# Windowed and cross attention followed by a top-two mixture of experts

A Trainium2 kernel in raw Bass, and a series of changes to it. Each change is traced through the code, then its result is given.

Sixteen attention units, eight batches in each of two layers, are walked in the order of `PLAN` by five engine programs inside one `nc.Block()`, and an expert stage follows. For each unit the tensor engine computes the scores twice: `N` puts queries on partitions in the two `nat` banks so that the vector engine can take negated row maxima into `negm`, and `T_` puts keys on partitions in the two `byk` banks with the negated maxima added through `MR` = 3 extra contraction rows. Masks enter PSUM as a product of `identb` with a mask tile that the Pool engine builds at the start, except `mq1`, which the vector engine's `N` applies in this version. The scalar engine applies `Exp`, and `PV` multiplies by `vone`, whose columns of ones give the sums that `Y1` divides by. Semaphores such as `nat_full`, `nat_free` and `masks_ready` order the engines, and `link` adds a wait on an engine's own preceding instruction where it is used.

## The inputs

The reference program's inputs, by name, type and shape:

~~~text
x: float32 [8, 256, 256]
ctx_1024: float32 [8, 256, 256]
L0_attn_Wqkv: float32 [768, 256]
L0_attn_bqkv: float32 [768]
L0_attn_Wo: float32 [256, 256]
L0_attn_bo: float32 [256]
L0_xattn_Wq: float32 [256, 256]
L0_xattn_bq: float32 [256]
L0_xattn_Wk: float32 [256, 256]
L0_xattn_bk: float32 [256]
L0_xattn_Wv: float32 [256, 256]
L0_xattn_bv: float32 [256]
L0_xattn_gamma: float32 [256]
L0_xattn_beta: float32 [256]
L0_ffn_w_router: float32 [256, 8]
L0_ffn_wi: float32 [8, 256, 1024]
L0_ffn_wo: float32 [8, 1024, 256]
~~~

## The kernel

This version passes the check below. Parts that the changes do not touch are left out, as marked.

~~~python
from contextlib import ExitStack
import concourse.bass as bass
from concourse import mybir
F32 = mybir.dt.float32
BF16 = mybir.dt.bfloat16
U32 = mybir.dt.uint32
ALU = mybir.AluOpType
ACT = mybir.ActivationFunctionType
AX = mybir.AxisListType.X
P = 128
B, T, D = 8, 256, 256
H, HD, WIN = 16, 16, 64
C = D // P
HC = H // C
QT = T // P
NT = B * QT
G = H // 4
Q_SLOTS = (0, 1, 0, 1, 2, 0)
K_SLOTS = (0, 0, 1, 1, 0, 2)
SIDE = len(Q_SLOTS) * 16
KR = 6 * HD
MR = 3
KEYS0 = {"s": 192, "c": 256}
JOBS = 3 * G
E, TOPK, CAP, F = 8, 2, 160, 1024
GROUPS = 2
GB = B // GROUPS
GT = NT // GROUPS
FC = F // P
REST = CAP - P
ZW = 2 * D // 8
NG = E * TOPK * GT
ROW = D + 4
TOKENS = NT * P
NO_TOKEN = 1e9
ID, GATE, ID4 = D, D + 1, D + 2
BAD = 4096.0
NEG = -3.0e38
EPS = 1e-5
UNITS = [("s", 0), ("s", 1), ("s", 2), ("s", 3), ("c", 0), ("s", 4), ("c", 1), ("s", 5), ("c", 2), ("s", 6), ("c", 3), ("s", 7),
         ("c", 4), ("c", 5), ("c", 6), ("c", 7)]
UNIT_OF = {u: k for k, u in enumerate(UNITS)}
PAIRS = 4
TOK = 3
X1S = 4
WSLOTS = 4
XES = 5
X_SLOT = (0, 1, 2, 3, 0, 1, 2, 0)
X_TURN = (1, 1, 1, 1, 2, 2, 2, 3)
X_BEFORE = {4: 0, 5: 1, 6: 2, 7: 4}
LOADS = ((-20, 0), (-17.3, 1), (-16, 2), (-5, 3), (-4, 4), (2, 5), (6, 6), (14, 7), (22, 8), (26, 9))
PASSES = [(e, 0) for e in range(E)] + [(e, 1) for e in reversed(range(E))]
def first_slot(k):
    return JOBS * k + (2 if k >= 4 else 0)
def in_order():
    plan = []
    def add(slot, name, k, n=0):
        plan.append((slot, len(plan), name, k, n))
    for k, (layer, b) in enumerate(UNITS):
# ... lines 60 to 86 left out
        add(n0 + 32.9, "YB", k)
    for at, i in LOADS:
        add(at, "LD", i)
    for n in range(GROUPS):
        end = first_slot(UNIT_OF[("c", (n + 1) * GB - 1)]) + 41
        for at, name in ((0, "GA"), (1, "GP"), (2, "GC"), (3, "GD")):
            add(end + at, name, n)
        for i in range(TOPK * GT):
            add(end + 3.1 + 0.75 * i, "GS", n, i)
# ... lines 96 to 112 left out
    for c in range(GB):
        add(begin[E] + 4.2 + 0.1 * c, "FL", 0, c)
        for at, name in ((2.6, "FM"), (2.8, "FR"), (4.5, "FF"), (4.6, "FN"), (4.9, "FS")):
            add(begin[E + 1 + c] + at, name, 0, c)
        add(begin[-1] + 1.6 + 0.01 * c, "FL", 1, c)
        for at, name in ((0, "FM"), (0.1, "FR"), (1.3, "FF"), (1.4, "FN"), (1.5, "FS")):
            add(begin[-1] + 2 + c + at, name, 1, c)
    return [seg[2:] for seg in sorted(plan)]
PLAN = in_order()
WORK_SEGS = ("QS", "KS", "VS", "KC", "XC", "QC", "VC", "FQ", "XR", "RT", "MT", "YA", "YB", "Y2", "WO", "GP", "XT", "H0", "H1", "H2", "EY")
WB = 3
WORK_TURN = {seg[0:2]: (i % WB, i // WB) for i, seg in enumerate(seg for seg in PLAN if seg[0] in WORK_SEGS)}
def weights_of(i):
    e = i if i < E else 2 * WSLOTS + 3 - i
    return e, e % WSLOTS
def weight_turn(e, n):
    return 1 if e < WSLOTS and n == 0 else 2 if e >= WSLOTS else 3
def attention_and_experts(nc: bass.Bass, a, out):
    with ExitStack() as ctx:
        def sb(name, shape, dt=F32):
            return ctx.enter_context(nc.sbuf_tensor(name, shape, dt))
        def sem(name):
            return ctx.enter_context(nc.semaphore(name))
        def sems(name, n):
            return [sem(f"{name}{i}") for i in range(n)]
        work = [ctx.enter_context(nc.psum_tensor(f"work{i}", [P, 512], F32)) for i in range(WB)]
        nat = [ctx.enter_context(nc.psum_tensor(f"nat{i}", [P, 512], F32)) for i in range(2)]
        byk = [ctx.enter_context(nc.psum_tensor(f"byk{i}", [P, 512], F32)) for i in range(2)]
        pv = ctx.enter_context(nc.psum_tensor("pv", [P, 512], F32))
        ident = sb("ident", [P, P])
        identb = sb("identb", [P, P], BF16)
        causal_q = sb("causal_q", [P, 1, P], BF16)
        window_q = sb("window_q", [P, 1, P], BF16)
        window_q1 = sb("window_q1", [P, 1, 192], BF16)
        causal_k = sb("causal_k", [P, 1, P], BF16)
        window_k0 = sb("window_k0", [P, 1, 192], BF16)
        window_k1 = sb("window_k1", [P, 1, P], BF16)
        mq0 = {"s": window_q, "c": causal_q}
        causal_q1 = sb("causal_q1", [P, 1, 256], BF16)
        after_mask = sb("after_mask", [P, 2, 2, 256], BF16)
        mq1 = {"s": window_q1, "c": causal_q1}
        mk0 = {"s": window_k0, "c": causal_k}
        mk1 = {"s": window_k1, "c": causal_k}
        ws = sb("ws", [P, C, 3 * D])
        woT = sb("woT", [P, C, D])
        wc = {n: sb(f"w{n}_c", [P, C, D]) for n in "qkv"}
        bias = sb("bias", [P, 4 * C])
        rows = sb("rows", [P, 5, D])
        bv = {"s": rows[:, 0, :], "c": rows[:, 1, :]}
        bo, gamma, beta = (rows[:, i, :] for i in (2, 3, 4))
        wr = sb("wr", [P, C, 8])
        xres = sb("xres", [P, NT, ROW])
        xT = sb("xT", [P, TOK, C, T])
        cT = sb("cT", [P, TOK, C, T])
        fq = sb("fq", [P, X1S, C, T])
        fk = sb("fk", [P, C, T])
        resq = sb("resq", [P, C, T])
        res_sk = sb("res_sk", [P, C, T])
        resk = sb("resk", [P, C, T])
        parts = {k: sb(f"parts_{k}", [P, 2, 3, C, T], BF16) for k in "qk"}
        PAIR_U = H * T
        arena = sb("arena", [P, PAIRS * PAIR_U])
        stack = {}
        for i in range(PAIRS):
            for n, side in enumerate("qk"):
                at = i * PAIR_U + n * PAIR_U // 2
                stack[side, i] = arena[:, at:at + PAIR_U // 2].bitcast(BF16).rearrange("p (h t) -> p h t", h=H)
        vone = {layer: sb(f"v_{layer}", [P, 2, QT, H, 32]) for layer in "sc"}
        negm = sb("negm", [P, 2, QT, H])
        rm = sb("rm", [P, QT, H])
        mp = sb("mp", [P, 2, QT, P], BF16)
# ... lines 184 to 220 left out
        def flat(tile, names):
            return tile[tuple([slice(None)] * len(tile.shape))].rearrange(f"p {names} -> p ({names})")
        no_rows = flat(fq, "s c t")[:, X1S * C * T - 4 * ROW:]
        wi, wo = [], []
# ... lines 225 to 237 left out
        x_dram = nc.dram_tensor("expert_x", [E * GROUPS * CAP, ROW], F32).ap()
        y_dram = nc.dram_tensor("token_y", [TOKENS + P + P // 4, D], F32).ap()
# ... lines 240 to 267 left out
        def wait(eng, semaphore, value):
            if value > 0:
                eng.wait_ge(semaphore, value)
        def computed(eng, name, k):
            b, n = WORK_TURN[name, k]
            eng.wait_ge(work_full[b], n + 1)
            return work[b]
        def emptied(eng, name, k):
            b, n = WORK_TURN[name, k]
            eng.wait_ge(work_free[b], n + 1)
        def released(name, k):
            return work_free[WORK_TURN[name, k][0]]
        def last_t(eng, k):
            eng.wait_ge(byk_full[(JOBS - 1) % 2], (JOBS * k + JOBS - 1) // 2 + 1)
        def walk(handlers):
            for name, k, n in PLAN:
                f = handlers.get(name)
                if f is not None:
                    layer, b = UNITS[k]
                    f(k, n, layer, b)
        def x_T(b):
            return xT[:, X_SLOT[b], :, :] if X_SLOT[b] < TOK else cT[:, TOK - 1, :, :]
        block = ctx.enter_context(nc.Block())
        @block.sync
        def _(sp):
# ... lines 293 to 295 left out
            def LX(k, n, layer, b):
                computed(sp, "VS", UNIT_OF["s", X_BEFORE[b]])
                sp.dma_start(x_T(b), a["x_T"][b]).then_inc(x_in[X_SLOT[b]], 16)
            def LC(k, n, layer, b):
                if b == 2:
                    computed(sp, "VS", UNIT_OF["s", 3])
                else:
                    computed(sp, "VC", UNIT_OF["c", b - TOK])
                sp.dma_start(cT[:, b % TOK, :, :], a["ctx_T"][b]).then_inc(c_in[b % TOK], 16)
# ... lines 305 to 311 left out
            def side_q(k, n, layer, b):
                stack_side("q", k)
            def side_k(k, n, layer, b):
                stack_side("k", k)
                if k < PAIRS:
                    if k == 0:
                        sp.wait_ge(pool_cols, 1)
                    sp.dma_start(stack["k", k][KR:KR + MR, :, :].rearrange("p h t -> p (h t)").rearrange("p (a b) -> p a b", b=P),
                                 onesb[0:MR, :].unsqueeze(1).broadcast_to([MR, H * T // P, P])).then_inc(ones_in[k], 16)
            def MT(k, n, layer, b):
                emptied(sp, "MT", k)
                for i in range(MR):
                    sp.dma_start(stack["q", k % PAIRS][KR + i:KR + i + 1, :, :], mT[i * H:(i + 1) * H, k % 2, :])\
                        .then_inc(m_rows[k % 2], 16)
# ... lines 326 to 345 left out
            def XS(k, n, layer, b):
                sp.wait_ge(x2_ready, b + 1)
                sp.dma_start(y_v[:, b * QT:(b + 1) * QT, :], xres[:, b * QT:(b + 1) * QT, 0:D]).then_inc(x2_stored, 16)
            def FL(n, c, layer, _):
                b = n * GB + c
                if c == 0:
                    for i in range(2):
                        sp.wait_ge(y_stored[i], 32 * (E // 2) * (n + 1))
                sp.dma_start(xres[:, b * QT:(b + 1) * QT, 0:D], y_v[:, b * QT:(b + 1) * QT, :]).then_inc(got_in[c], 16)
            def FS(n, c, layer, _):
                b = n * GB + c
                sp.wait_ge(out_ready, b + 1)
                sp.dma_start(out_v[:, b * QT:(b + 1) * QT, :], xres[:, b * QT:(b + 1) * QT, 0:D]).then_inc(out_stored, 16)
            walk({"LX": LX, "LC": LC, "SQ": side_q, "SC": side_q, "SK": side_k, "CK": side_k, "MT": MT, "EL": EL, "XS": XS, "FL": FL, "FS": FS})
            sp.wait_ge(out_stored, 16 * B)
        @block.tensor
        def _(pe):
            def work_job(name, k, emit):
                b, n = WORK_TURN[name, k]
                wait(pe, work_free[b], n)
                emit(work[b]).then_inc(work_full[b], 1)
            def transposes(bank, srcs):
                for i, src in enumerate(srcs):
                    last = nc.tensor.transpose(bank[:, i * P:(i + 1) * P], src, ident[:, :])
                return last
            def by_feature(bank, w, m0, tokens):
                for m in range(C):
                    for c in range(C):
                        last = nc.tensor.matmul(bank[:, m * T:(m + 1) * T], w[:, c, m0 + m * P:m0 + (m + 1) * P], tokens[:, c, :],
                                                start=(c == 0), stop=(c == C - 1))
                return last
            def by_token(bank, w, n0, tokens):
                for t in range(QT):
                    for c in range(C):
                        last = nc.tensor.matmul(bank[:, t * D:(t + 1) * D], tokens[:, c, t * P:(t + 1) * P], w[:, c, n0:n0 + D],
                                                start=(c == 0), stop=(c == C - 1))
                return last
            def QS(k, n, layer, b):
                if b == 0:
                    pe.wait_ge(ws_in, 16)
                pe.wait_ge(x_in[X_SLOT[b]], 16 * X_TURN[b])
                work_job("QS", k, lambda bank: by_feature(bank, ws, 0, x_T(b)))
            def KS(k, n, layer, b):
                work_job("KS", k, lambda bank: by_feature(bank, ws, D, x_T(b)))
            def VS(k, n, layer, b):
                if b == 0:
                    pe.wait_ge(w_s_v_in, 16)
                work_job("VS", k, lambda bank: by_token(bank, ws, 2 * D, x_T(b)))
            def KC(k, n, layer, b):
                if b == 0:
                    pe.wait_ge(wc_in["k"], 16)
                pe.wait_ge(c_in[b % TOK], 16 * (b // TOK + 1))
                work_job("KC", k, lambda bank: by_feature(bank, wc["k"], 0, cT[:, b % TOK, :, :]))
            def VC(k, n, layer, b):
                if b == 0:
                    pe.wait_ge(wc_in["v"], 16)
                work_job("VC", k, lambda bank: by_token(bank, wc["v"], 0, cT[:, b % TOK, :, :]))
            def XC(k, n, layer, b):
                pe.wait_ge(x1_ready, b + 1)
                work_job("XC", k, lambda bank: transposes(
                    bank, [x1[:, b % X1S, t, c * P:(c + 1) * P] for c in range(C) for t in range(QT)]))
            def QC(k, n, layer, b):
                if b == 0:
                    pe.wait_ge(wc_in["q"], 16)
                emptied(pe, "XC", k)
                work_job("QC", k, lambda bank: by_feature(bank, wc["q"], 0, x1_T))
            def bank_scores(bank, mask, heads, w, at, emit_pair):
                if mask is not None:
                    mw = mask.shape[2]
                    nc.tensor.matmul(bank[:, 0:heads * w].rearrange("p (h t) -> p h t", t=w)[:, :, at:at + mw], identb[:, :],
                                     mask[:, :, :].broadcast_to([P, heads, mw]), start=True, stop=False, skip_group_check=True)
                for i in range(heads):
                    lhsT, rhs = emit_pair(i)
                    last = nc.tensor.matmul(bank[:, i * w:(i + 1) * w], lhsT, rhs, start=(mask is None and i == 0), stop=(i == heads - 1),
                                            skip_group_check=True)
                return last
            def N(k, j, layer, b):
                q, ks = stack["q", k % PAIRS], stack["k", k % PAIRS]
                if j == 0:
                    if k == 0:
                        pe.wait_ge(masks_ready, 1)
                    pe.wait_ge(stacked["q"][k % PAIRS], SIDE * (k // PAIRS + 1))
                    pe.wait_ge(stacked["k"][k % PAIRS], SIDE * (k // PAIRS + 1))
                job = JOBS * k + j
                wait(pe, nat_free[job % 2], job // 2)
                g, i = divmod(j, 3)
                bank = nat[job % 2]
                if i == 0:
                    h0 = 4 * g
                    last = bank_scores(bank, mq0[layer], 4, P, 0, lambda h: (q[0:KR, h0 + h, 0:P], ks[0:KR, h0 + h, 0:P]))
                else:
                    h0, w = 4 * g + 2 * (i - 1), KEYS0[layer]
                    last = bank_scores(bank, None, 2, w, 0,
                                       lambda h: (q[0:KR, h0 + h, P:T], ks[0:KR, h0 + h, T - w:T]))
                last.then_inc(nat_full[job % 2], 1)
            def MT(k, n, layer, b):
                pe.wait_ge(mp_ready, k + 1)
                def emit(bank):
                    o = bank[:, :].bitcast(BF16)
                    for t in range(QT):
                        last = nc.tensor.transpose(o[:, t * P:(t + 1) * P], mp[:, k % 2, t, :], identb[:, :])
                    return last
                work_job("MT", k, emit)
            def T_(k, j, layer, b):
                q, ks = stack["q", k % PAIRS], stack["k", k % PAIRS]
                if j == 0:
                    pe.wait_ge(m_rows[k % 2], 16 * MR * (k // 2 + 1))
                    if k < PAIRS:
                        pe.wait_ge(ones_in[k], 16)
                job = JOBS * k + j
                wait(pe, exp_ready, job - 1)
                g, i = divmod(j, 3)
                bank = byk[job % 2]
                if i < 2:
                    h0, w = 4 * g + 2 * i, KEYS0[layer]
                    last = bank_scores(bank, mk0[layer], 2, w, 0, lambda h: (ks[0:KR + MR, h0 + h, 0:P], q[0:KR + MR, h0 + h, 0:w]))
                else:
                    h0 = 4 * g
                    last = bank_scores(bank, mk1[layer], 4, P, 0, lambda h: (ks[0:KR + MR, h0 + h, P:T], q[0:KR + MR, h0 + h, P:T]))
                last.then_inc(byk_full[job % 2], 1)
            def PV(k, g, layer, b):
                pe.wait_ge(exp_ready, JOBS * k + 3 * g + 3)
# ... lines 468 to 475 left out
                for kt in range(QT):
                    for j in range(4):
                        cols, src = ((0, KEYS0[layer]), (0, KEYS0[layer])) if kt == 0 else ((P, T), (256, 384))
                        last = nc.tensor.matmul(pv[32 * j:32 * j + 32, o + cols[0]:o + cols[1]], vone[layer][:, b % 2, kt, 4 * g + j, :],
                                                probs[:, g % 2, j, src[0]:src[1]], start=(kt == 0), stop=(kt == QT - 1),
                                                skip_group_check=True)
                last.then_inc(pv_full, 1)
            def Y1(name, t):
                def handle(k, n, layer, b):
                    pe.wait_ge(yT_ready, 2 * (k + 1))
                    work_job(name, k, lambda bank: transposes(bank, [yT[:, g, t * P:(t + 1) * P] for g in range(G)]))
                return handle
            def FQ(k, n, layer, b):
                work_job("FQ", k, lambda bank: transposes(
                    bank, [fq[:, b % X1S, c, t * P:(t + 1) * P] for t in range(QT) for c in range(C)]))
            def Y2(k, n, layer, b):
                pe.wait_ge(ynat_ready, b + 1)
                work_job("Y2", k, lambda bank: transposes(
                    bank, [ynat["s"][:, t, c * P:(c + 1) * P] for c in range(C) for t in range(QT)]))
            def WO(k, n, layer, b):
                if b == 0:
                    pe.wait_ge(w_s_o_in, 16)
                emptied(pe, "Y2", k)
                work_job("WO", k, lambda bank: by_token(bank, woT, 0, yn_T))
            def XR(k, n, layer, b):
                pe.wait_ge(x2_ready, b + 1)
                work_job("XR", k, lambda bank: transposes(
                    bank, [xres[:, b * QT + t, c * P:(c + 1) * P] for c in range(C) for t in range(QT)]))
# ... lines 504 to 514 left out
            def GP(n, _, layer, b):
                pe.wait_ge(pool_consts, 1)
                pe.wait_ge(choice_ready, n + 1)
                def emit(bank):
                    nc.tensor.matmul(bank[:, 0:NG], tri[:, :], choice[:, n, :], start=True, stop=True)
                    return nc.tensor.matmul(bank[:, NG:2 * NG], onesb[:, :], choice[:, n, :], start=False, stop=True, skip_group_check=True)
                work_job("GP", n, emit)
# ... lines 522 to 564 left out
        def _(act):
            nc.scalar.preload_act_table_set("natural_log_exp_and_others")
            def two(bank):
                return bank[:, :].rearrange("p (a b) -> p a b", a=2)
            def biased(dst, name, k, first, func):
                bank = computed(act, name, k)
                for m in range(C):
                    last = nc.scalar.activation(dst[:, m, :], bank[:, m * T:(m + 1) * T], func, bias=bias[:, first + m:first + m + 1])
                return last
            def parts_free(side, k):
                if k >= 2:
                    act.wait_ge(stacked[side][(k - 2) % PAIRS], SIDE * ((k - 2) // PAIRS + 1))
            def QS(k, n, layer, b):
                if b == 0:
                    act.wait_ge(bias_in, 16)
                parts_free("q", k)
                biased(parts["q"][:, k % 2, 0, :, :], "QS", k, 0, ACT.Identity).then_inc(part0["q"], 1)
            def KS(k, n, layer, b):
                parts_free("k", k)
                biased(parts["k"][:, k % 2, 0, :, :], "KS", k, C, ACT.Identity).then_inc(part0["k"], 1)
# ... lines 585 to 592 left out
            def KC(k, n, layer, b):
                parts_free("k", k)
                if b > 0:
                    act.wait_ge(split["k"], UNIT_OF["c", b - 1] + 1)
                biased(parts["k"][:, k % 2, 0, :, :], "KC", k, 3 * C, ACT.Relu).then_inc(part0["k"], 1)
                biased(fk[:, :, :], "KC", k, 3 * C, ACT.Relu).then_inc(released("KC", k), 1)
            def copy_out(name, dst, prior=None):
                def handle(k, n, layer, b):
                    bank = computed(act, name, k)
                    if prior is not None and b > 0:
                        computed(act, prior, UNIT_OF[layer, b - 1])
                    nc.scalar.activation(dst[:, :, :], two(bank), ACT.Copy).then_inc(released(name, k), 1)
                return handle
            def MT(k, n, layer, b):
                bank = computed(act, "MT", k)
                wait(act, m_rows[k % 2], 16 * MR * (k // 2))
                nc.scalar.activation(mT[:, k % 2, :], bank[0:MR * H, :].bitcast(BF16)[:, 0:T], ACT.Copy).then_inc(released("MT", k), 1)
            def T_(k, j, layer, b):
# ... lines 611 to 613 left out
                if i == 0:
                    wait(act, pv_full, G * k + g - 1)
                act.wait_ge(byk_full[job % 2], job // 2 + 1)
                bank = byk[job % 2]
                if i < 2:
                    dst, src = probs[:, g % 2, 2 * i:2 * i + 2, 0:n0], bank[:, 0:2 * n0].rearrange("p (a b) -> p a b", a=2)
                else:
                    dst, src = probs[:, g % 2, :, 256:384], bank[:, :].rearrange("p (a b) -> p a b", a=4)
                nc.scalar.activation(dst, src, ACT.Exp, scale=0.25).then_inc(exp_ready, 1)
            def PV(k, g, layer, b):
                if g % 2 == 0:
# ... lines 625 to 630 left out
            def rstd_of(norm, number, y, variance, log):
# ... lines 632 to 635 left out
                act.wait_ge(lnv_ready[norm], number + 1)
                nc.scalar.activation(y, log, ACT.Exp, scale=-0.5).then_inc(rstd_ready[norm], 1)
            def R1(k, n, layer, b):
                rstd_of("c", 2 * b, rstd["c"][:, :], mv["c"][:, :, 1], lnv["c"][:, :])
            def R2(k, n, layer, b):
                rstd_of("c", 2 * b + 1, rstd["c"][:, :], mv["c"][:, :, 1], lnv["c"][:, :])
            def R3(k, n, layer, b):
                rstd_of("s", b, rstd["s"][:, :], mv["s"][:, :, 1], lnv["s"][:, :])
            def GC(n, _, layer, b):
                act.wait_ge(diff_ready, n + 1)
                nc.scalar.activation(expd[:, n * GT:(n + 1) * GT, :], diff[:, n * GT:(n + 1) * GT, :], ACT.Exp).then_inc(expd_ready, 1)
# ... lines 647 to 678 left out
            def clear(k, n, layer, b):
                if b == 0:
                    act.wait_ge(zeros_ready, 1)
                    nc.scalar.dma_start(x_dram.rearrange("(p n a) d -> p n (a d)", p=P, a=4),
                                        no_rows.unsqueeze(1).broadcast_to([P, E * GROUPS * CAP // P // 4, 4 * ROW])).then_inc(cleared, 16)
            def XT(x, _, layer, b):
                bank = computed(act, "XT", x)
                if x >= 2:
                    computed(act, "H2", x - 2)
                nc.scalar.activation(xeT[x % 2][:, :, :], bank[:, 0:C * CAP].rearrange("p (c t) -> p c t", c=C), ACT.Copy)\
                    .then_inc(released("XT", x), 1)
# ... lines 690 to 698 left out
            def FR(n, c, layer, _):
                b = n * GB + c
                t = slice(b * QT, (b + 1) * QT)
                rstd_of("out", b, last_rstd[:, t], last_mv[:, t, 1], last_log[:, t])
            def FN(n, c, layer, _):
                b = n * GB + c
                act.wait_ge(shift_ready, b + 1)
                for t in range(b * QT, (b + 1) * QT):
                    last = nc.scalar.activation(xres[:, t, 0:D], xres[:, t, 0:D], ACT.Identity, bias=last_shift[:, t:t + 1],
                                                scale=last_rstd[:, t:t + 1])
                last.then_inc(out_ready, 1)
            walk({"QS": QS, "KS": KS, "KC": KC, "QC": QC, "XC": copy_out("XC", x1_T), "Y2": copy_out("Y2", yn_T, "WO"),
                  "XR": copy_out("XR", x2_T, "RT"), "MT": MT, "T": T_, "PV": PV, "R1": R1, "R2": R2, "R3": R3, "GC": GC, "XB": clear, "LD": LD, "WL": WL,
                  "XT": XT, "H0": hidden("H0", range(0, 3)), "H2": hidden("H2", range(6, 8)), "FR": FR, "FN": FN})
        @block.vector
        def _(dve):
            V = nc.vector
            seq = [0]
            def link(ins):
                seq[0] += 1
                ins.then_inc(dve_seq, 1)
                dve.wait_ge(dve_seq, seq[0])
# ... lines 721 to 736 left out
            def SQ(k, n, layer, b):
                split_psum("q", "QS", k, b, 0, resq)
            def SK(k, n, layer, b):
                split_psum("k", "KS", k, b, C, res_sk)
            def LD(i, n, layer, b):
                if i in (2, 3):
                    link(V.memset(vone["sc"[i - 2]][:, :, :, :, :], 1.0))
# ... lines 744 to 746 left out
                wait(dve, split["q"], k)
                p = [parts["q"][:, k % 2, i, :, :] for i in range(3)]
                link(V.tensor_tensor(resq[:, :, :], fq[:, b % X1S, :, :], p[0], ALU.subtract))
                link(V.tensor_copy(p[1], resq[:, :, :]))
                V.tensor_tensor(p[2], resq[:, :, :], p[1], ALU.subtract).then_inc(split["q"], 1)
            def v_out(name, k, layer, b):
                if b == 0:
                    dve.wait_ge(rows_in, 16)
                if b >= 2:
                    dve.wait_ge(pv_full, G * UNIT_OF[layer, b - 2] + G)
                bank = computed(dve, name, k)
                return V.tensor_tensor(vone[layer][:, b % 2, :, :, 0:HD], bank[:, :].rearrange("p (t h d) -> p t h d", t=QT, h=H),
                                       bv[layer].unsqueeze(1).broadcast_to([P, QT, D]).rearrange("p t (h d) -> p t h d", h=H), ALU.add)
            def VS(k, n, layer, b):
                v_out("VS", k, layer, b).then_inc(released("VS", k), 1)
            def VC(k, n, layer, b):
                v_out("VC", k, layer, b).then_inc(released("VC", k), 1)
            def N(k, j, layer, b):
                job = JOBS * k + j
                g, i = divmod(j, 3)
                bank = nat[job % 2]
                dve.wait_ge(nat_full[job % 2], job // 2 + 1)
                if i == 0:
                    dst, src = negm[:, k % 2, 0, 4 * g:4 * g + 4], bank[:, :].rearrange("p (h k) -> p h k", h=4)
                    V.tensor_reduce(dst, src, AX, ALU.max, negate=True).then_inc(nat_free[job % 2], 1)
                else:
                    w = KEYS0[layer]
                    if job == 1:
                        dve.wait_ge(masks_ready, 1)
                    for h in range(2):
                        head = 4 * g + 2 * i - 2 + h
                        last = V.tensor_tensor_reduce(out=after_mask[:, job % 2, h, 0:w], in0=bank[:, h * w:(h + 1) * w], in1=mq1[layer][:, 0, :], scale=-1.0,
                                                      scalar=-NEG, op0=ALU.add, op1=ALU.min, accum_out=negm[:, k % 2, 1, head:head + 1])
                    last.then_inc(nat_free[job % 2], 1)
            def MP(k, n, layer, b):
                for i in range(2):
                    dve.wait_ge(nat_free[i], JOBS // 2 * (k + 1))
                if k >= 2:
                    computed(dve, "MT", k - 2)
                m, p = negm[:, k % 2, :, :], [mp[:, k % 2, :, i * H:(i + 1) * H] for i in range(3)]
                link(V.tensor_copy(p[0], m))
                link(V.tensor_tensor(rm[:, :, :], m, p[0], ALU.subtract))
                link(V.tensor_copy(p[1], rm[:, :, :]))
                V.tensor_tensor(p[2], rm[:, :, :], p[1], ALU.subtract).then_inc(mp_ready, 1)
            def moments(layer):
                for t in range(QT):
                    i = V.bn_stats(stats[layer][:, t, :], r[layer][:, t, :])
                link(i)
                for t in range(QT):
                    i = V.bn_aggr(mv[layer][:, t, :], stats[layer][:, t, :])
                i.then_inc(var_ready[layer], 1)
            def newton_step(y, variance, tmp):
                link(V.tensor_tensor(tmp, y, y, ALU.mult))
                link(V.scalar_tensor_tensor(out=tmp, in0=variance, scalar=EPS, in1=tmp, op0=ALU.add, op1=ALU.mult))
                link(V.tensor_scalar(tmp, tmp, -0.5, 1.5, ALU.mult, ALU.add))
                link(V.tensor_tensor(y, y, tmp, ALU.mult))
            def refine(layer, number):
                dve.wait_ge(rstd_ready[layer], number + 1)
                newton_step(rstd[layer][:, :], mv[layer][:, :, 1], newton[:, :])
            def Y1(name, t):
                def handle(k, n, layer, b):
                    bank = computed(dve, name, k)
                    if layer == "s" and b > 0:
                        computed(dve, "Y2", UNIT_OF["s", b - 1])
                    y = bank[:, :].rearrange("p (h d) -> p h d", h=H)
                    link(V.reciprocal(rec[:, t, :], y[:, :, HD]))
                    i = V.tensor_tensor(ynat[layer][:, t, :].rearrange("p (h d) -> p h d", h=H), y[:, :, 0:HD],
                                        rec[:, t, :].unsqueeze(2).broadcast_to([P, H, HD]), ALU.mult)
                    i.then_inc(released(name, k), 1)
                    if layer == "s" and t == QT - 1:
                        emptied(dve, "YA", k)
                        emptied(dve, "YB", k)
# ... lines 819 to 847 left out
            def scaled(layer, dst_of):
                for t in range(QT):
                    i = V.tensor_scalar(dst_of(t), r[layer][:, t, :], mv[layer][:, t, 0:1], rstd[layer][:, t:t + 1],
                                        ALU.subtract, ALU.mult)
                return i
            def L2(k, n, layer, b):
                refine("c", 2 * b + 1)
                scaled("c", lambda t: xres[:, b * QT + t, 0:D]).then_inc(x2_ready, 1)
# ... lines 856 to 862 left out
            def L3(k, n, layer, b):
                refine("s", b)
                scaled("s", lambda t: x1[:, b % X1S, t, :]).then_inc(x1_ready, 1)
            def RT(k, n, layer, b):
                bank = computed(dve, "RT", k)
                V.tensor_copy(logits[:, b * QT:(b + 1) * QT, :], bank[:, 0:QT * 8].rearrange("p (t e) -> p t e", t=QT))\
                    .then_inc(released("RT", k), 1)
# ... lines 870 to 890 left out
            def GC(n, _, layer, b):
# ... lines 892 to 898 left out
                link(V.tensor_tensor(before[:, :], before[:, :], choice[:, n, :], ALU.mult))
                link(V.tensor_reduce(pos[:, n, :], before[:, :].rearrange("p (e kt) -> p kt e", e=E), AX, ALU.add))
                V.tensor_scalar(late[:, n, :], pos[:, n, :], float(CAP), BAD, ALU.is_gt, ALU.mult)
                link(V.tensor_tensor(slot[:, n, :], slot[:, n, :], pos[:, n, :], ALU.add))
                link(V.tensor_tensor(slot[:, n, :], slot[:, n, :], late[:, n, :], ALU.add))
                V.tensor_copy(put[:, n * TOPK * GT:(n + 1) * TOPK * GT], slot[:, n, :]).then_inc(routed, 1)
            def GD(n, _, layer, b):
                tiles = slice(n * GT, (n + 1) * GT)
                dve.wait_ge(expd_ready, n + 1)
                link(V.tensor_reduce(esum[:, tiles], expd[:, tiles, :], AX, ALU.add))
                link(V.reciprocal(esum[:, tiles], esum[:, tiles]))
                V.tensor_tensor(gates[:, tiles, :], expd[:, tiles, 0:TOPK], esum[:, tiles].unsqueeze(2).broadcast_to([P, GT, TOPK]), ALU.mult)\
                    .then_inc(gates_ready, 1)
            def H1(x, _, layer, b):
                bank = computed(dve, "H1", x)
                if x >= 2:
                    computed(dve, "EY", x - 2)
                V.tensor_scalar(hT[x % 2][:, 3:6, :], bank[:, 0:3 * CAP].rearrange("p (f t) -> p f t", f=3), 0.0, None, ALU.max)\
                    .then_inc(released("H1", x), 1)
            def EY(x, _, layer, b):
# ... lines 919 to 922 left out
                if x == 0:
                    dve.wait_ge(pool_cols, 1)
                V.tensor_scalar(target[:, x % 2, 0:1], x_e[:, 0, ID:ID + 1], spare[:, 0:1], None, ALU.min)
                V.tensor_scalar(target[:, x % 2, 1:2], x_e[:, 1, ID4:ID4 + 1], quarter[:, :], spare[:, 1:2], ALU.add, ALU.min).then_inc(targets, 1)
                V.tensor_scalar(ye[x % 2][:, 1, 0:ZW], bank[:, D:D + ZW], x_e[:, 1, GATE:GATE + 1], None, ALU.mult)
                V.tensor_scalar(ye[x % 2][:, 0, :], bank[:, 0:D], x_e[:, 0, GATE:GATE + 1], None, ALU.mult).then_inc(released("EY", x), 1)
            def FM(n, c, layer, _):
                b = n * GB + c
# ... lines 931 to 937 left out
                i.then_inc(var_ready["out"], 1)
            def FF(n, c, layer, _):
                b = n * GB + c
                dve.wait_ge(rstd_ready["out"], b + 1)
                tiles = slice(b * QT, (b + 1) * QT)
                newton_step(last_rstd[:, tiles], last_mv[:, tiles, 1], last_newton[:, tiles])
                V.scalar_tensor_tensor(out=last_shift[:, tiles], in0=last_mv[:, tiles, 0], scalar=-1.0, in1=last_rstd[:, tiles],
                                       op0=ALU.mult, op1=ALU.mult).then_inc(shift_ready, 1)
            walk({"LD": LD, "SQ": SQ, "SK": SK, "SC": SC, "VS": VS, "VC": VC, "N": N, "MP": MP, "YA": Y1("YA", 0), "YB": Y1("YB", 1),
                  "FQ": FQ, "L1": L1, "L2": L2, "WO": WO, "L3": L3, "RT": RT, "GA": GA, "GC": GC, "GD": GD,
                  "H1": H1, "EY": EY, "FM": FM, "FF": FF})
        @block.gpsimd
        def _(pool):
            g_ = nc.gpsimd
            seq = [0]
            def link(ins):
                seq[0] += 1
                ins.then_inc(pool_seq, 1)
                pool.wait_ge(pool_seq, seq[0])
            def keep(m, base, cm, step):
                return g_.affine_select(out=m[:, :, :], in_=m[:, :, :], compare_op=ALU.is_ge, fill=NEG, base=base,
                                        pattern=[[0, 1], [step, m.shape[2]]], channel_multiplier=cm)
            g_.memset(ident[:, :], 0.0)
            g_.memset(identb[:, :], 0.0)
            for m in (causal_q, window_q, window_q1, causal_q1, causal_k, window_k0, window_k1):
                last = g_.memset(m[:, :, :], 0.0)
            link(last)
            g_.affine_select(out=identb[:, :], in_=identb[:, :], compare_op=ALU.not_equal, fill=1.0, base=0,
                             pattern=[[-1, P]], channel_multiplier=1)
            g_.affine_select(out=ident[:, :], in_=ident[:, :], compare_op=ALU.not_equal, fill=1.0, base=0,
                             pattern=[[-1, P]], channel_multiplier=1).then_inc(ident_ready, 1)
            keep(causal_q, 0, 1, -1)
            keep(window_q, 0, 1, -1)
            keep(window_q1, P - WIN, 1, -1)
            keep(causal_q1, P, 1, -1)
            keep(causal_k, 0, -1, 1)
            keep(window_k0, 0, -1, 1)
            link(keep(window_k1, 0, -1, 1))
            keep(window_q, WIN - 1, -1, 1)
            keep(window_q1, -1, -1, 1)
            keep(window_k0, WIN - 1, 1, -1)
            keep(window_k1, WIN - 1, 1, -1).then_inc(masks_ready, 1)
            g_.memset(no_rows, NO_TOKEN).then_inc(zeros_ready, 1)
            for j in range(P // REST):
                link(g_.memset(quarter[j * REST:(j + 1) * REST, :], float(j)))
            link(g_.iota(spare[:, 0:1], [[0, 1]], base=TOKENS, channel_multiplier=1, allow_small_or_imprecise_dtypes=True))
            link(g_.iota(spare[:, 1:2], [[0, 1]], base=4 * (TOKENS + P), channel_multiplier=1, allow_small_or_imprecise_dtypes=True))
            g_.memset(onesb[:, :], 1.0).then_inc(pool_cols, 1)
            g_.memset(tri[:, :], 1.0)
            g_.memset(goes_on[:, :], 1.0)
            for n in range(GROUPS):
                g_.memset(gbase[:, n, :], float(n * CAP - 1))
            link(g_.iota(iota_e[:, :], [[1, E]], base=0, channel_multiplier=0, allow_small_or_imprecise_dtypes=True))
            link(g_.memset(goes_on[:, :].rearrange("p (a b) -> p a b", b=TOPK * GT)[:, :, 0:1], 0.0))
            g_.affine_select(out=tri[:, :], in_=tri[:, :], compare_op=ALU.is_ge, fill=0.0, base=0,
                             pattern=[[1, P]], channel_multiplier=-1).then_inc(pool_consts, 1)
            link(g_.memset(xres[:, :, D:ROW], 0.0))
            g_.iota(xres[:, :, ID:ID + 1], [[P, NT], [0, 1]], base=0, channel_multiplier=1, allow_small_or_imprecise_dtypes=True)
            g_.iota(xres[:, :, ID4:ID4 + 1], [[4 * P, NT], [0, 1]], base=0, channel_multiplier=4, allow_small_or_imprecise_dtypes=True)\
                .then_inc(numbered, 1)
            def put_gates(tile, tiles, k):
                g_.tensor_copy(xres[:, tile:tile + tiles, GATE], gates[:, tile:tile + tiles, k]).then_inc(ids_ready, 1)
# ... lines 1000 to 1007 left out
            def XB(k, n, layer, b):
# ... lines 1009 to 1012 left out
                x_b = xres[:, b * QT:(b + 1) * QT, 0:D]
                g_.tensor_tensor(x_b, x_b, bo.unsqueeze(1).broadcast_to([P, QT, D]), ALU.add).then_inc(xb_ready, 1)
            def XA(k, n, layer, b):
                pool.wait_ge(x1_ready, b + 1)
                computed(pool, "XC", k)
                x1_b = x1[:, b % X1S, :, :]
                g_.tensor_tensor(x1_b, x1_b, beta.unsqueeze(1).broadcast_to([P, QT, D]), ALU.add).then_inc(x1b_ready, 1)
            def VC(k, n, layer, b):
                emptied(pool, "VC", k)
                v = vone["c"][:, b % 2, :, :, 0:HD]
                g_.tensor_scalar(v, v, 0.0, None, ALU.max).then_inc(v_ready, 1)
            def GS(n, i, layer, b):
                k, j = divmod(i, GT)
                half = j // (GT // 2)
                tile = n * GT + j
                if i == 0:
# ... lines 1029 to 1035 left out
                    pool.wait_ge(ids_ready, 3 * n + 1)
                if k == 1 and j % (GT // 2) == 0:
                    pool.wait_ge(put_done[0][half], GT // 2 * 16 * (n + 1))
                    put_gates(tile, GT // 2, 1)
# ... lines 1040 to 1044 left out
            def ES(x, _, layer, b):
# ... lines 1046 to 1051 left out
                pool.indirect_dma_start(out=y_dram, out_offset=bass.IndirectOffsetOnAxis(ap=target[:, x % 2, 0:1], axis=0),
                                        in_=ye[x % 2][:, 0, :], in_offset=None, compute_op=ALU.add).then_inc(y_stored[x % 2], 16)
                pool.indirect_dma_start(out=y_dram.rearrange("n (j d) -> (n j) d", j=4),
                                        out_offset=bass.IndirectOffsetOnAxis(ap=target[:, x % 2, 1:2], axis=0),
                                        in_=ye[x % 2][:, 1, 0:ZW], in_offset=None, compute_op=ALU.add).then_inc(y_stored[x % 2], 16)
            walk({"CK": CK, "XB": XB, "XA": XA, "VC": VC, "GS": GS, "ES": ES})
def by_partition(a):
    import numpy as np
    n, m = a.shape
    return np.ascontiguousarray(a.reshape(n // P, P, m).transpose(1, 0, 2))
def by_place_in_head(a):
    import numpy as np
    shape = a.shape[:-1]
    return np.ascontiguousarray(np.moveaxis(a.reshape(shape + (HC, C, HD)), (-3, -2, -1), (-1, -3, -2)).reshape(shape + (D,)))
# ... lines 1066 to 1085 left out
def kernel(**inputs):
# ... lines 1087 to 1091 left out
    for name, array in laid_out({name: np.asarray(array) for name, array in inputs.items()}).items():
        arrays[f"in_{name}"] = np.ascontiguousarray(array)
        a[name] = nc.dram_tensor(f"in_{name}", array.shape, mybir.dt.from_np(array.dtype), kind="ExternalInput").ap()
    out = nc.dram_tensor("out", [B, T, D], F32, kind="ExternalOutput").ap()
# ... lines 1096 to 1099 left out
~~~

## The check

Each version is built for the chip and then run in the instruction-level simulator with its race detector on. The run must end, and the outputs must be finite and agree with the reference within bounds. A version can fail by a data race (a PSUM bank conflict among them), a semaphore race, a deadlock, NaN or inf, wrong values, a read of memory that it has not written, or a refusal by the build. The simulator fills memory that was never written with NaN and refuses most reads of bytes that still belong to an earlier tile.

## Change 1, to the kernel above

~~~diff
--- before.py
+++ after.py
@@ -149,7 +149,7 @@
         window_k1 = sb("window_k1", [P, 1, P], BF16)
         mq0 = {"s": window_q, "c": causal_q}
         causal_q1 = sb("causal_q1", [P, 1, 256], BF16)
-        after_mask = sb("after_mask", [P, 2, 2, 256], BF16)
+        after_mask = sb("after_mask", [P, 256], BF16)
         mq1 = {"s": window_q1, "c": causal_q1}
         mk0 = {"s": window_k0, "c": causal_k}
         mk1 = {"s": window_k1, "c": causal_k}
@@ -775,7 +775,7 @@
                         dve.wait_ge(masks_ready, 1)
                     for h in range(2):
                         head = 4 * g + 2 * i - 2 + h
-                        last = V.tensor_tensor_reduce(out=after_mask[:, job % 2, h, 0:w], in0=bank[:, h * w:(h + 1) * w], in1=mq1[layer][:, 0, :], scale=-1.0,
+                        last = V.tensor_tensor_reduce(out=after_mask[:, 0:w], in0=bank[:, h * w:(h + 1) * w], in1=mq1[layer][:, 0, :], scale=-1.0,
                                                       scalar=-NEG, op0=ALU.add, op1=ALU.min, accum_out=negm[:, k % 2, 1, head:head + 1])
                     last.then_inc(nat_free[job % 2], 1)
             def MP(k, n, layer, b):
~~~

The change shrinks `after_mask` to one `[P, 256]` buffer, so that every `tensor_tensor_reduce` in the vector engine's `N` writes its elementwise output to the same bytes. Two things are to be checked: whether no instruction reads `after_mask` after a later one has overwritten it, and whether successive writes to the same bytes of `after_mask`, with no semaphore wait between them, are ordered.

Each `tensor_tensor_reduce` in `N` has two destinations: `out=after_mask[:, 0:w]` for the elementwise values, and `accum_out=negm[:, k % 2, 1, head:head + 1]` for the minimum. `MP` takes `negm[:, k % 2, :, :]`, which has its own column for every head. The value that is carried on therefore does not pass through the overwritten buffer, and the first place holds.

Take `k` = 0, layer "s", job 1, so that `g` = 0, `i` = 1 and `w` = 192. The waits on `nat_full[1]` and `masks_ready` both stand before `for h in range(2):`. Then `h` = 0 writes columns 0 to 191 of `after_mask`, and `h` = 1 writes the same 192 columns. Neither goes through `link`, and only the second carries an increment, `last.then_inc(nat_free[job % 2], 1)`. The first write signals nothing, and no wait separates the two.

The Trainium skill's VectorE page says that the drain between two operations is not a data-visibility fence, so the queue alone does not order them for the race detector. A chip would not be harmed, since both writes are scratch, but the second write is a data race.

Verdict: it fails with a data race.

Result: the version failed with a data race.

~~~text
RaceCondition: Single-core race (core 0)
WRITE(after_mask) without proper synchronization with prior op WRITE(after_mask) which is DVE instruction #22, but this WRITE is only synchronized with DVE instructions through #19.
Prior Instruction I-6037 : DVE TENSOR_TENSOR_REDUCE_ADD_MIN wait:S[masks_ready]>=1 out=[dt.bfloat16@after_mask_set:[[256, 128], [1, 192]], dt.float32@negm_set+16:[[64, 128], [1, 1]]] in=[dt.float32@nat1_set:[[512, 128], [1, 192]], dt.bfloat16@window_q1_set:[[192, 128], [1, 192]], 300000000000000000000000000000000000000, -1] isa_opcode=174 verify=True op_name=TENSOR_TENSOR_REDUCE_ADD_MIN rd1_en=True subdim=0 shape=CustomDveShape.TTSS imm2=0.0 row=1 perf_max=0 stateful=False 
[cut]
~~~

## Change 2, to the kernel above

~~~diff
--- before.py
+++ after.py
@@ -768,16 +768,11 @@
                 dve.wait_ge(nat_full[job % 2], job // 2 + 1)
                 if i == 0:
                     dst, src = negm[:, k % 2, 0, 4 * g:4 * g + 4], bank[:, :].rearrange("p (h k) -> p h k", h=4)
-                    V.tensor_reduce(dst, src, AX, ALU.max, negate=True).then_inc(nat_free[job % 2], 1)
                 else:
                     w = KEYS0[layer]
-                    if job == 1:
-                        dve.wait_ge(masks_ready, 1)
-                    for h in range(2):
-                        head = 4 * g + 2 * i - 2 + h
-                        last = V.tensor_tensor_reduce(out=after_mask[:, job % 2, h, 0:w], in0=bank[:, h * w:(h + 1) * w], in1=mq1[layer][:, 0, :], scale=-1.0,
-                                                      scalar=-NEG, op0=ALU.add, op1=ALU.min, accum_out=negm[:, k % 2, 1, head:head + 1])
-                    last.then_inc(nat_free[job % 2], 1)
+                    dst = negm[:, k % 2, 1, 4 * g + 2 * i - 2:4 * g + 2 * i]
+                    src = bank[:, 0:2 * w].rearrange("p (h k) -> p h k", h=2)
+                V.tensor_reduce(dst, src, AX, ALU.max, negate=True).then_inc(nat_free[job % 2], 1)
             def MP(k, n, layer, b):
                 for i in range(2):
                     dve.wait_ge(nat_free[i], JOBS // 2 * (k + 1))
~~~

The change replaces the masked `tensor_tensor_reduce` pair in the vector engine's `N` with one `tensor_reduce` that takes the negated maximum of the scores without the mask. Two things are to be checked: whether a maximum in `negm` that includes masked keys still leaves usable sums after `Exp`, and whether the new `dst` and `src` match the heads and columns that each job writes.

In `T_` the tensor engine adds `mk0[layer]` or `mk1[layer]`, so a masked key stands near -3.0e38 and `ACT.Exp` with `scale=0.25` makes it 0 whatever `negm` holds. For an allowed key, a maximum over more keys is never below its score, so the exponent is at most 0 up to rounding. The larger offset is one common factor per query row, and `Y1` divides it out through `y[:, :, HD]`, the sum from a ones column of `vone`. An fp32 sum vanishes only near exponent -87, a raw gap of 348 between two dot products over 16 places, or almost 22 per place. The printed lines do not bound the inputs, but projections of order one stay far inside that.

The tensor engine's `N` puts head `4 * g + 2 * (i - 1)` in columns 0 to `w` - 1 and the next head in `w` to `2 * w` - 1. `src` splits `bank[:, 0:2 * w]` into the same two runs, and `dst` starts at the same head. `negate=True` gives the sign of the first branch. Each job still increments `nat_free[job % 2]` once, six per bank and unit, as `MP` counts.

Verdict: it passes the check.

Result: the version passed the check.

## Change 3, on top of change 2

~~~diff
--- before.py
+++ after.py
@@ -148,9 +148,7 @@
         window_k0 = sb("window_k0", [P, 1, 192], BF16)
         window_k1 = sb("window_k1", [P, 1, P], BF16)
         mq0 = {"s": window_q, "c": causal_q}
-        causal_q1 = sb("causal_q1", [P, 1, 256], BF16)
-        after_mask = sb("after_mask", [P, 2, 2, 256], BF16)
-        mq1 = {"s": window_q1, "c": causal_q1}
+        mq1 = {"s": window_q1, "c": causal_q}
         mk0 = {"s": window_k0, "c": causal_k}
         mk1 = {"s": window_k1, "c": causal_k}
         ws = sb("ws", [P, C, 3 * D])
@@ -435,7 +433,7 @@
                     last = bank_scores(bank, mq0[layer], 4, P, 0, lambda h: (q[0:KR, h0 + h, 0:P], ks[0:KR, h0 + h, 0:P]))
                 else:
                     h0, w = 4 * g + 2 * (i - 1), KEYS0[layer]
-                    last = bank_scores(bank, None, 2, w, 0,
+                    last = bank_scores(bank, mq1[layer], 2, w, w - mq1[layer].shape[2],
                                        lambda h: (q[0:KR, h0 + h, P:T], ks[0:KR, h0 + h, T - w:T]))
                 last.then_inc(nat_full[job % 2], 1)
             def MT(k, n, layer, b):
@@ -954,7 +952,7 @@
                                         pattern=[[0, 1], [step, m.shape[2]]], channel_multiplier=cm)
             g_.memset(ident[:, :], 0.0)
             g_.memset(identb[:, :], 0.0)
-            for m in (causal_q, window_q, window_q1, causal_q1, causal_k, window_k0, window_k1):
+            for m in (causal_q, window_q, window_q1, causal_k, window_k0, window_k1):
                 last = g_.memset(m[:, :, :], 0.0)
             link(last)
             g_.affine_select(out=identb[:, :], in_=identb[:, :], compare_op=ALU.not_equal, fill=1.0, base=0,
@@ -964,7 +962,6 @@
             keep(causal_q, 0, 1, -1)
             keep(window_q, 0, 1, -1)
             keep(window_q1, P - WIN, 1, -1)
-            keep(causal_q1, P, 1, -1)
             keep(causal_k, 0, -1, 1)
             keep(window_k0, 0, -1, 1)
             link(keep(window_k1, 0, -1, 1))
~~~

The change has `bank_scores` add `mq1` to the second-half query scores in `nat`, uses `causal_q` in place of `causal_q1`, and drops `causal_q1` and `after_mask`. Two things are to be checked: whether `causal_q` at column `w - mq1[layer].shape[2]` masks the same keys as the full-width mask, and whether columns the mask matmul leaves unwritten are overwritten by the `start=False` score matmuls.

The full-width tile came from `keep(causal_q1, P, 1, -1)`, which leaves 0 where 128 + p - column >= 0. Columns 0 to 127 are therefore 0 on every partition, and a later column is open up to 128 + p. `causal_q` is 128 wide with p - column >= 0, and `w - mq1[layer].shape[2]` is 256 - 128 = 128. Shifted there, it opens columns up to 128 + p, the same keys. For layer "s" the offset is 192 - 192 = 0, and `window_q1` spans the whole row. The tensor engine waits for `masks_ready` before job 0.

In layer "c" the mask matmul writes columns 128 to 255 and 384 to 511 of a 512-column bank. The Trainium skill's PSUM page says that a first matmul clears the written-bits of the whole 2 KiB bank over the quadrants it writes, here all four, and that a strided output sets bits only on columns it addresses. Each score matmul then overwrites the 128 clear columns of its head and adds to the 128 set ones. In layer "s" all 384 columns are set, and every score is added.

Verdict: it passes the check.

Result: the version passed the check.

## Change 4, on top of change 2

~~~diff
--- before.py
+++ after.py
@@ -954,7 +954,7 @@
                                         pattern=[[0, 1], [step, m.shape[2]]], channel_multiplier=cm)
             g_.memset(ident[:, :], 0.0)
             g_.memset(identb[:, :], 0.0)
-            for m in (causal_q, window_q, window_q1, causal_q1, causal_k, window_k0, window_k1):
+            for m in (causal_q, window_q, window_q1, causal_k, window_k0, window_k1):
                 last = g_.memset(m[:, :, :], 0.0)
             link(last)
             g_.affine_select(out=identb[:, :], in_=identb[:, :], compare_op=ALU.not_equal, fill=1.0, base=0,
~~~

The change takes `causal_q1` out of the list of mask tiles that the Pool engine sets to zero before the `affine_select` calls. Two things are to be checked: whether every byte that the remaining `keep(causal_q1, P, 1, -1)` reads has been written, and whether `link(last)` still orders the other memsets before the `affine_select` calls that read their tiles.

`keep` calls `affine_select(out=m[:, :, :], in_=m[:, :, :], ...)`, so it reads its whole tile as well as writing it. For `causal_q1` that is 128 partitions of 256 bf16 values, 512 bytes each. The condition 128 + p - column >= 0 copies `in_` where it holds: columns 0 to 128 on partition 0, and all 256 columns on partition 127. The shortened loop has six tiles and `causal_q1` is not among them, so `keep(causal_q1, P, 1, -1)` is the first instruction to touch the tile. Its input is memory that was never written.

The loop still ends with `window_k1`, and `link(last)` increments `pool_seq` on that memset and waits for it. By the Trainium skill's GPSIMD page each core takes its instructions in turn and completion needs all eight, so the earlier memsets are done as well, and the second place holds.

In the version it starts from, the vector engine's `N` reduces the bank without `mq1` and the tensor engine's `N` passes `None`, so a chip's scores would not be harmed. The check refuses the read itself, at the fourth `keep`.

Verdict: it reads memory that it has not written, or goes out of bounds.

Result: the version read memory that it had not written, or went out of bounds.

~~~text
RuntimeError: Attempt to read data for sbuf tensor causal_q1 (id: 14) accessed memory that's uninitialized
~~~
